# A change to a kernel

A Trainium2 kernel in Tile. Each change is traced through the code before it is run; then its result is given, and at the end why.

## The inputs

The reference program's inputs, by name, type and shape:

~~~text
x: float32 [4, 1024, 256]
ctx_768: float32 [4, 77, 192]
mask_BxS2_bk0: bool [4, 77]
g_xattn: float32 [2]
g_ffn: float32 [2]
L0_xattn_ln_x_g: float32 [192]
L0_xattn_ln_x_b: float32 [192]
L0_xattn_ln_l_g: float32 [256]
L0_xattn_ln_l_b: float32 [256]
L0_xattn_qn_g: float32 [64]
L0_xattn_kn_g: float32 [64]
L0_xattn_Wq: float32 [256, 256]
L0_xattn_Wkv: float32 [512, 192]
L0_xattn_Wlkv: float32 [512, 256]
L0_xattn_Wo: float32 [256, 256]
L0_xattn_bo: float32 [256]
L0_ffn_Wr: float32 [256, 64]
L0_ffn_br: float32 [64]
L0_ffn_Wup: float32 [64, 256, 64]
L0_ffn_bup: float32 [64, 64]
L0_ffn_Wgate: float32 [64, 256, 64]
L0_ffn_bgate: float32 [64, 64]
L0_ffn_Wdown: float32 [64, 64, 256]
L0_ffn_bdown: float32 [64, 256]
L1_xattn_Wq: float32 [256, 1024]
L1_xattn_Wk: float32 [192, 1024]
L1_xattn_Wv: float32 [192, 1024]
L1_xattn_Wo: float32 [1024, 256]
L1_xattn_bo: float32 [256]
L1_ffn_clip_x: float32 [1]
L1_ffn_clip_down: float32 [1]
L1_ffn_w_gate: float32 [704, 256]
L1_ffn_w_up: float32 [704, 256]
L1_ffn_w_down: float32 [256, 704]
~~~

## The kernel

This version passes the check below. Parts that the changes do not touch are left out, as marked.

~~~python
from contextlib import ExitStack
import concourse.bass as bass
import concourse.tile as tile
from concourse import mybir
from concourse.masks import make_identity
from concourse._compat import with_exitstack
F32 = mybir.dt.float32
F32R = mybir.dt.float32r
BF16 = mybir.dt.bfloat16
I32 = mybir.dt.int32
U8 = mybir.dt.uint8
AF = mybir.ActivationFunctionType
ALU = mybir.AluOpType
AX = mybir.AxisListType
PSUM = bass.MemoryType.PSUM
DRAM = bass.MemoryType.DRAM
B, S, D = 4, 1024, 256
T = B * S
NC = 77
DC = 192
H0, DH = 4, 64
E, HE = 64, 64
EPS = 1e-5
# ... lines 24 to 26 left out
LAG = 3
PROJ = 12
DIV = 7
# ... lines 30 to 35 stand in the diff
FI = 704
FC = 6
MAGIC = 12582912.0
# ... lines 39 to 44 left out
def rsqrt_steps(nc, pool, y, v, p, n, tag):
    t = pool.tile([128, n], I32, tag=f"{tag}_i", name=f"{tag}_i")
    a = pool.tile([128, n], F32, tag=f"{tag}_a", name=f"{tag}_a")
    hv = pool.tile([128, n], F32, tag=f"{tag}_h", name=f"{tag}_h")
    nc.vector.tensor_scalar(t[:p], v.bitcast(I32), 1, None, op0=ALU.logical_shift_right)
    yield
    nc.vector.tensor_scalar(y.bitcast(I32), t[:p], -1.0, float(0x5F3759DF), op0=ALU.mult, op1=ALU.add)
    yield
    nc.vector.tensor_scalar(hv[:p], v, -0.5, None, op0=ALU.mult)
    for _ in range(3):
        yield
        nc.vector.tensor_tensor(a[:p], y, y, ALU.mult)
        yield
        nc.vector.tensor_tensor(a[:p], a[:p], hv[:p], ALU.mult)
        yield
        nc.vector.scalar_tensor_tensor(y, a[:p], 1.5, y, ALU.add, ALU.mult)
def rsqrt(*args):
    for _ in rsqrt_steps(*args):
# ... lines 63 to 68 left out
def setup(nc, tc, ctx, a):
    s = Env()
    s.a, s.tc = a, tc
    cp = ctx.enter_context(tc.tile_pool(name="const", bufs=1, reuse_waits="tile"))
    s.cp = cp
    s.ident = cp.tile([128, 128], F32, name="ident")
# ... lines 75 to 83 left out
    s.gt = cp.tile([128, 4], F32, name="gt")
# ... lines 85 to 89 left out
    nc.scalar.activation(s.sig, cl, AF.Tanh, scale=0.5)
# ... lines 91 to 97 left out
    s.br = cp.tile([128, E], F32, name="br")
# ... lines 99 to 101 left out
    s.a_d = nc.dram_tensor("a_dram", [B, D, NK], F32, kind="Internal").ap()
    s.b_d = nc.dram_tensor("b_dram", [B, NK, D], F32, kind="Internal").ap()
# ... lines 104 to 107 left out
    s.wdd = nc.dram_tensor("wdd_dram", [128, FC, D], BF16, kind="Internal").ap()
# ... lines 109 to 111 left out
    s.sd = nc.dram_tensor("s_dram", [2, E, T - S], F32, kind="Internal").ap()
# ... lines 113 to 116 left out
def bound(nc, tc, s):
    with tc.tile_pool(name="bound", bufs=1, reuse_waits="tile") as pool:
# ... lines 119 to 131 left out
    NT = B * NC
    lo_engine = nc.gpsimd if busy else nc.vector
    copies = (nc.scalar.copy, nc.scalar.copy if busy else nc.vector.tensor_copy)
    def parts(raw, p, n, tag, name, bufs=bufs):
        hi = pool.tile([128, n], F32R, tag=tag + "h", name=f"{name}_h", bufs=bufs)
        lo = pool.tile([128, n], F32R, tag=tag + "l", name=f"{name}_l", bufs=bufs)
# ... lines 138 to 141 left out
        raw = pool.tile([128, D], F32, tag="raw", name=f"{name}_raw", bufs=bufs)
        nc.sync.dma_start(raw, src)
        hl = pool.tile([128, D], F32R, tag=name[:2], name=f"{name}_hl", bufs=bufs)
# ... lines 145 to 151 left out
        raw = stage(f"craw{c}_{heads[0]}")[:, 0:NT]
        nc.sync.dma_start(raw[:p], a["ctxT"][o:o + p, :])
        cx.append(parts(raw[:p], p, NT, f"cx{c}", f"cx{c}_{heads[0]}", 1))
    def weights(n, h):
        out = []
        both = pool.tile([128, 2, 2, 64], F32, tag="raw", name=f"w{n}{h}_raw", bufs=bufs)
        for c, (o, p) in enumerate(((0, 128), (128, 64))):
            raw = both[:, c]
            nc.sync.dma_start(raw[:p], a["w" + n + "1"][o:o + p, h * 64:(h + 1) * 64].unsqueeze(1).broadcast_to([p, 2, 64]))
            out.append(parts(raw[:p].rearrange("p t d -> p (t d)"), p, 128, "wkv", f"w{n}{h}{c}", 2))
        return out
# ... lines 163 to 171 left out
        hi = pool.tile([128, NT], F32R, tag=n + "th", name=f"{n}t{h}_h", bufs=bufs)
        lo = pool.tile([128, NT], F32R, tag=n + "tl", name=f"{n}t{h}_l", bufs=bufs)
# ... lines 174 to 207 left out
    src, xa = [src[h] for h in halves], [xa[h] for h in halves]
    bs = sm.tile([128, 8, 6], F32, tag="ln1bs", name=f"ln1bs{b}")
    mv = sm.tile([128, 8, 2], F32, tag="ln1mv", name=f"ln1mv{b}")
# ... lines 211 to 243 left out
    mx = sm.tile([128, 8], F32, tag="mx", name=f"mx{b}")
# ... lines 245 to 253 left out
        pt = pm(f"st{b}{half}")
# ... lines 255 to 259 left out
def phase_a(nc, tc, s, shift):
    a = s.a
    slot = int(shift)
    gcol = s.gcol if shift else s.gcol0
    with ExitStack() as ctx:
        wp = ctx.enter_context(tc.tile_pool(name="a_w", bufs=1, reuse_waits="tile"))
        sp = ctx.enter_context(tc.tile_pool(name="a_s", bufs=1, reuse_waits="tile"))
        sm = ctx.enter_context(tc.tile_pool(name="a_m", bufs=2, reuse_waits="tile"))
        kq = [ctx.enter_context(tc.tile_pool(name="a_kq", bufs=1, reuse_waits="tile"))]
        turns = dict.fromkeys(RING, 0)
        ps_m = ctx.enter_context(tc.tile_pool(name="ps_m", bufs=3, reuse_waits="tile", space=PSUM))
# ... lines 271 to 277 left out
        def tmp(name, bufs=4):
            return sp.tile([128, 512], F32, tag="tmp", name=name, bufs=bufs)
        XT, XS = {}, {}
        def fetch(b, j):
            xt = XT[b, j] = sp.tile([128, 2, D], F32, tag="xt", name=f"xt{b}{j}", bufs=2)
            t0 = b * 8 + j * 2
            nc.sync.dma_start(xt, a["x"][t0 * 128:t0 * 128 + 256, :].rearrange("(t p) d -> p t d", p=128))
        def stats(b, j, v):
            bs = sm.tile([128, 2, 6], F32, tag="bs", name=f"bs{b}{j}")
            mv = sm.tile([128, 2, 2], F32, tag="xmv", name=f"mv{b}{j}", bufs=3)
            for i in range(2):
                nc.vector.bn_stats(bs[:, i], XT[b, j][:, i])
                nc.vector.bn_aggr(mv[:, i], bs[:, i])
            nc.vector.tensor_scalar(v, mv[:, :, 1:2].squeeze(2), 1.0 + EPS, EPS * EPS, op0=ALU.mult, op1=ALU.add)
            return mv
        fetch(0, 0)
        fetch(0, 1)
        xv = sm.tile([128, 2], F32, name="xv")
# ... lines 296 to 468 left out
        with ExitStack() as c0:
            st = c0.enter_context(tc.tile_pool(name="a_st", bufs=1, reuse_waits="tile"))
# ... lines 471 to 474 left out
            else:
                p0 = c0.enter_context(tc.tile_pool(name="p_0", bufs=1, reuse_waits="tile"))
                pp = c0.enter_context(tc.tile_pool(name="p_ps", bufs=5, reuse_waits="tile", space=PSUM))
# ... lines 478 to 485 left out
        kq.append(ctx.enter_context(tc.tile_pool(name="a_kq2", bufs=1, reuse_waits="tile")))
        pp = ctx.enter_context(tc.tile_pool(name="a_p", bufs=4, reuse_waits="tile"))
        ps_s = ctx.enter_context(tc.tile_pool(name="ps_s", bufs=3, reuse_waits="tile", space=PSUM))
        ps_o = ctx.enter_context(tc.tile_pool(name="ps_o", bufs=2, reuse_waits="tile", space=PSUM))
# ... lines 490 to 492 left out
        def rows(b, half):
            return s.x1d[slot, b * S + half * 512:b * S + half * 512 + 512, :].rearrange("(t p) d -> p t d", p=128)
        XA, OHL, PO, MX = {}, {}, {}, {}
# ... lines 496 to 516 left out
            mx = pp.tile([128, 512], F32, tag="mx", name=f"mx{b}{h}{half}", bufs=1)
# ... lines 518 to 540 left out
            (nc.gpsimd if LO[c] == "P" else nc.vector).tensor_tensor(el[:n], e[:n], eh.bitcast(F32)[:n], ALU.subtract)
# ... lines 542 to 596 left out
        late, pend = [], []
# ... lines 598 to 663 left out
    src, k = sc, 2
# ... lines 665 to 692 left out
    src = dst
# ... lines 694 to 703 left out
        src = dst
# ... lines 705 to 707 left out
def select(nc, tc, s, pool, psp):
# ... lines 709 to 713 left out
    bufs = [pool.tile([128, 2048], F32, name=f"sel_b{i}") for i in range(3)]
# ... lines 715 to 717 left out
    G = 32
    small = {}
    def sm(name, n, dt=F32):
# ... lines 721 to 745 left out
    gt, eq = sm("gt", G), sm("eq", G)
    ct = sm("ct", 2)
    nc.vector.tensor_scalar(gt, gs, th, None, op0=ALU.is_gt)
# ... lines 749 to 786 left out
    lo = sm("lo", 4)
# ... lines 788 to 803 left out
def phase_b(nc, tc, s, ctx):
    a = s.a
    s.fsd = nc.dram_tensor("fs_dram", [E, T], F32, kind="Internal").ap()
    s.hd = nc.dram_tensor("h_dram", [NE, 128, T], F32, kind="Internal").ap()
    NP = E // 2
    xrp = ctx.enter_context(tc.tile_pool(name="xres", bufs=1, reuse_waits="tile"))
    s.xr = [xrp.tile([128, 8, D], F32, name=f"xr{b}") for b in range(B)]
# ... lines 811 to 816 stand in the diff
        tp = cb.enter_context(tc.tile_pool(name="b_t", bufs=3, reuse_waits="tile"))
        psu = cb.enter_context(tc.tile_pool(name="psu", bufs=2, reuse_waits="tile", space=PSUM))
        bu = xp.tile([128, NP], F32, name="bu")
        bg = xp.tile([128, NP], F32, name="bg")
# ... lines 821 to 841 stand in the diff
                ps = psu.tile([128, 512], F32, tag=t, name=f"ps{t}{p}_{k}")
                for c in range(2):
                    mm3(nc, ps, (w[j][0][:, c], w[j][1][:, c]), (xt[k][0][:, c], xt[k][1][:, c]), c == 0, c == 1)
                out.append(ps)
            return out
        with ExitStack() as ce:
# ... lines 848 to 855 stand in the diff
                    nc.scalar.copy(hi[:, c], raw)
                    (nc.vector if k < 6 else nc.gpsimd).tensor_tensor(lo[:, c], raw, hi.bitcast(F32)[:, c], ALU.subtract)
                xt.append((hi, lo))
            w = {}
            def early(p, k):
                if p not in w:
                    w[p] = ugw(p)
                pu, pg = hidden(p, k, w[p])
                sg = tp.tile([128, 512], F32, tag="sg", name=f"sg{p}_{k}")
# ... lines 865 to 870 left out
            with tc.tile_pool(name="b_f", bufs=1, reuse_waits="tile") as fp:
# ... lines 872 to 892 left out
            sp = ce.enter_context(tc.tile_pool(name="sel", bufs=1, reuse_waits="tile"))
            p0 = ce.enter_context(tc.tile_pool(name="p_1", bufs=1, reuse_waits="tile"))
            psp = ce.enter_context(tc.tile_pool(name="p_ps", bufs=2, reuse_waits="tile", space=PSUM))
# ... lines 896 to 904 left out
            for _ in fill:
                pass
# ... lines 907 to 913 stand in the diff
        def scaled(p, k, w):
            f = fs_of(p, k)
# ... lines 916 to 918 left out
            else:
                pu, pg = hidden(p, k, w)
                sg = tp.tile([128, 512], F32, tag="sg", name=f"sg{p}_{k}")
# ... lines 922 to 925 left out
        def parts(t, n):
            hi = hp.tile([128, 512], F32R, tag="hh", name=f"hh{n}")
            lo = hp.tile([128, 512], F32R, tag="hl", name=f"hl{n}")
# ... lines 929 to 931 left out
        def down(k, hs, ws, more=None):
            po = psd.tile([128, 4, D], F32, tag="d", name=f"pd{k}_{ws[0][0].name}")
            for t in range(4):
                w = slice(t * 128, (t + 1) * 128)
# ... lines 936 to 947 stand in the diff
            for k in range(8):
                for i in range(4):
                    jobs.append((g * 4 + i, k, True, i == 3))
# ... lines 951 to 968 stand in the diff
                if last:
                    whole.append((n + 2, k, hs[fresh]))
                    hs[fresh] = []
            if whole and whole[0][0] <= n or n == len(jobs) + 2:
# ... lines 973 to 982 stand in the diff
    ones = pool.tile([128, 128], F32, name="ones128")
    nc.gpsimd.memset(ones, 1.0)
# ... lines 985 to 987 left out
    jobs = [(n, d, c) for n, d in (("w_gate", s.wgd), ("w_up", s.wud)) for c in range(FC)] + [("w_down", s.wdd, c) for c in range(2)]
# ... lines 989 to 991 left out
        raw = pool.tile([128, w], F32, tag=f"qr{w}", name=f"{n}{c}_r", bufs=2 if w == D else 1)
        nc.sync.dma_start(raw[:p], a[n][c * 128:c * 128 + p, :])
        return raw, p, w
    raw = load(jobs[0][0], 0)
    for i, (n, d, c) in enumerate(jobs):
        yield
        (r, p, w), raw = raw, load(jobs[i + 1][0], jobs[i + 1][2]) if i + 1 < len(jobs) else None
        if n == "w_down":
            sw = pool.tile([128, 1], F32, tag="sd", name=f"wd{c}_s", bufs=2)
        else:
# ... lines 1002 to 1008 stand in the diff
        nc.gpsimd.tensor_scalar(r[:p], r[:p], MAGIC - 128.0, MAGIC + 127.0, op0=ALU.max, op1=ALU.min)
        nc.gpsimd.tensor_scalar(q[:p], r[:p], -MAGIC, 1.0, op0=ALU.add, op1=ALU.mult)
# ... lines 1011 to 1022 left out
                nc.sync.dma_start(d[:x, (o + k) // 128, c * 128:c * 128 + p], o2[:x, k:k + p])
        if n == "w_down":
            dg = pool.tile([128, 128], F32, tag="dg", name=f"dg{c}", bufs=1)
# ... lines 1026 to 1118 stand in the diff
            pl = ps_s.tile([128, 3, 512], F32, tag="s", name=f"sim{i}")
            for j, (h, n) in enumerate(HB):
                m = slice(h * NC, (h + n) * NC)
# ... lines 1122 to 1124 left out
            mx = sm.tile([128, H1], F32, tag="mx", name=f"mx{i}", bufs=4)
            p = P[i] = sp.tile([128, H1, NC], F32, tag="p", name=f"p{i}", bufs=3)
            pf = p.rearrange("p h n -> p (h n)")
            w = 6 * NC
            nc.scalar.copy(pf[:, 0:2 * w].rearrange("p (j n) -> p j n", n=w), pl[:, 0:2, 0:w])
# ... lines 1130 to 1136 stand in the diff
            sr = sm.tile([128, H1], F32, tag="sr", name=f"sr{i}", bufs=4)
# ... lines 1138 to 1144 stand in the diff
            for q in range(3):
                pt = ps_m.tile([128, 512], F32, tag="m", name=f"pt{i}_{q}")
# ... lines 1147 to 1162 left out
        def values(i):
            Bm = AB[i // 8][1]
            po = ps_o.tile([128, 512], F32, tag="o", name=f"o{i}")
            for kc, (ph, pw, r) in enumerate(PT.pop(i)):
# ... lines 1167 to 1206 stand in the diff
                exps(i - 1)
# ... lines 1208 to 1240 stand in the diff
    return sc
def phase_d(nc, tc, s):
# ... lines 1243 to 1249 stand in the diff
        s.swd = dp.tile([128, D], F32, name="swd")
        nc.sync.dma_start(s.wgT, s.wgd)
# ... lines 1252 to 1257 left out
        sx = act_scale(nc, s, dp, zm, s.sig[:, 0:1], "sx")
        sg = dp.tile([128, FC], F32, name="sg")
        su = dp.tile([128, FC], F32, name="su")
        nc.vector.tensor_scalar(sg, s.swg, sx[:, 0:1], None, op0=ALU.mult)
# ... lines 1262 to 1275 stand in the diff
                for j in range(2):
# ... lines 1277 to 1308 stand in the diff
    s = setup(nc, tc, ctx, a)
    s.out = out
    s.slot = bound(nc, tc, s)
    with tc.If(s.slot != 0):
        phase_a(nc, tc, s, True)
    with order(tc, ORDER["a"]):
        phase_a(nc, tc, s, False)
# ... lines 1316 to 1326 stand in the diff
    import numpy as np
    f = np.ascontiguousarray
# ... lines 1329 to 1382 left out
~~~

## The check

Each version is built for the chip and then run in the instruction-level simulator with its race detector on. The run must end, and the outputs must be finite and agree with the reference within bounds. A version can fail by a data race, a semaphore race, a deadlock, NaN or inf, wrong values, a read of memory that it has not written, or a refusal by the build. The simulator fills memory that was never written with NaN and refuses most reads of bytes that still belong to an earlier tile. Tile gives a tile its slot at its first write; tiles of one tag take their slots in the order in which the code first writes them, while other ready work may be reordered; a deadlock over slots is found when the kernel is built. The race detector takes semaphore waits and drains, with what follows from them, as order. Queue order serves between TensorE's matmuls and transposes, except in the row-tile case below; on another engine it does not order a compute instruction's write after an earlier compute instruction's read, whatever the distance. It also counts as data races, when nothing orders them, two engines on one PSUM bank and 32-partition quadrant, reads included; two matmuls from different row tiles of one tiling mode into one bank and quadrant; and two Pool instructions in which different Q7 cores both read or both write the same 16 partitions, the cores being counted from each operand's start partition. A wait on an engine's compute instruction covers its earlier compute instructions. Most reads of SBUF or PSUM bytes last written under another tensor's name are refused, padding included.

## Change 1, to the kernel above

~~~diff
--- before.py
+++ after.py
@@ -30,6 +30,8 @@
 VW = 5 * DH + 8
 PFIRST = 4
 LO = "DPDDPDDPD"
+DPOOL = (1, 4)
+DLAG = 2
 H1 = 16
 NK = H1 * NC
 NKC = (NK + 127) // 128
@@ -811,6 +813,7 @@
     one = bass.ds(s.slot, 1)
     def load_xr(b):
         nc.sync.dma_start(s.xr[b], s.x1d[one, b * S:(b + 1) * S, :].rearrange("o (t p) d -> p (o t) d", p=128))
+    second = s.second = Second(nc, tc, s)
     with ExitStack() as cb:
         xp = cb.enter_context(tc.tile_pool(name="b_x", bufs=1, reuse_waits="tile"))
         wp = cb.enter_context(tc.tile_pool(name="b_w", bufs=6, reuse_waits="tile"))
@@ -821,21 +824,20 @@
         nc.sync.dma_start(bu, a["bup"])
         nc.sync.dma_start(bg, a["bgate"])
         xt = []
-        def weights(src, shape, n, scale=None):
+        def weights(pool, src, shape, n, nb, scale=None):
             raw = tp.tile([128] + shape, F32, tag="wraw", name=f"{n}_raw", bufs=4)
             nc.sync.dma_start(raw, src)
-            nb = 8 if n[:2] == "wd" else 5
-            hi = wp.tile([128] + shape, F32R, tag=n[:2] + "h", name=f"{n}_h", bufs=nb)
-            lo = wp.tile([128] + shape, F32R, tag=n[:2] + "l", name=f"{n}_l", bufs=nb)
+            hi = pool.tile([128] + shape, F32R, tag=n[:2] + "h", name=f"{n}_h", bufs=nb)
+            lo = pool.tile([128] + shape, F32R, tag=n[:2] + "l", name=f"{n}_l", bufs=nb)
             if scale is not None:
                 nc.scalar.activation(raw, raw, AF.Copy, scale=scale)
             nc.scalar.copy(hi, raw)
             nc.gpsimd.tensor_tensor(lo, raw, hi.bitcast(F32), ALU.subtract)
             return hi, lo
         def ugw(p):
-            return [weights(a[n][:, p * 128:(p + 1) * 128].rearrange("(c p) n -> p c n", p=128), [2, 128], f"{t}{p}") for n, t in (("wup", "wu"), ("wgate", "wg"))]
+            return [weights(wp, a[n][:, p * 128:(p + 1) * 128].rearrange("(c p) n -> p c n", p=128), [2, 128], f"{t}{p}", 5) for n, t in (("wup", "wu"), ("wgate", "wg"))]
         def dw(p):
-            return weights(a["wdown"][p * 128:(p + 1) * 128, :], [D], f"wd{p}", s.gt[:, 2:3])
+            return weights(hp, a["wdown"][p * 128:(p + 1) * 128, :], [D], f"wd{p}", 8, s.gt[:, 2:3])
         def hidden(p, k, w):
             out = []
             for j, t in enumerate("ug"):
@@ -848,8 +850,10 @@
             psm = ce.enter_context(tc.tile_pool(name="psm", bufs=2, reuse_waits="tile", space=PSUM))
             def load(k):
                 src = s.xtd[one, :, k * 512:(k + 1) * 512].squeeze(0) if k < 6 else s.xt3d[:, (k - 6) * 512:(k - 5) * 512]
-                hi = xp.tile([128, 2, 512], F32R, name=f"xh{k}")
-                lo = xp.tile([128, 2, 512], F32R, name=f"xl{k}")
+                if k < 4:
+                    hi, lo = (second.slot(0, k, t, f"x{t}{k}")[:, 0:1024].rearrange("p (c n) -> p c n", c=2) for t in "hl")
+                else:
+                    hi, lo = (xp.tile([128, 2, 512], F32R, name=f"x{t}{k}") for t in "hl")
                 for c in range(2):
                     raw = tp.tile([128, 512], F32, tag="g", name=f"xraw{k}{c}")
                     nc.sync.dma_start(raw, src[c * 128:(c + 1) * 128])
@@ -907,7 +911,7 @@
         hp = cb.enter_context(tc.tile_pool(name="b_h", bufs=6, reuse_waits="tile"))
         psd = cb.enter_context(tc.tile_pool(name="psd", bufs=2, reuse_waits="tile", space=PSUM))
         def fs_of(p, k):
-            f = hp.tile([128, 512], F32, tag="f", name=f"f{p}_{k}", bufs=4)
+            f = hp.tile([128, 512], F32, tag="f", name=f"f{p}_{k}", bufs=3)
             for h in range(2):
                 nc.sync.dma_start(f[h * 64:(h + 1) * 64], s.fsd[2 * p + h:2 * p + h + 1, k * 512:(k + 1) * 512].broadcast_to([64, 512]))
             return f
@@ -936,12 +940,17 @@
                 for i, (h, wd) in enumerate(zip(hs, ws)):
                     mm3(nc, po[:, t], (h[0][:, w], h[1][:, w]), wd, i == 0, i == len(hs) - 1 and more is None)
                 if more is not None:
-                    nc.tensor.matmul(po[:, t], more[0][:, w], more[1], start=False, stop=True)
+                    for i in range(2):
+                        nc.tensor.matmul(po[:, t], more[:, w], bd[i], start=False, stop=i == 1)
             xv = s.xr[k // 2][:, k % 2 * 4:k % 2 * 4 + 4]
             nc.vector.tensor_tensor(xv, po, xv, ALU.add)
-        bd = xp.tile([E, D], F32, name="bd")
-        nc.sync.dma_start(bd, a["bdown"])
-        nc.vector.tensor_scalar(bd, bd, s.gt[:E, 2:3], None, op0=ALU.mult)
+        braw = tp.tile([128, D], F32, tag="sg", name="bd_raw")
+        bd = [hp.tile([128, D], F32R, name=f"bd{i}", bufs=1) for i in range(2)]
+        for i in range(2):
+            nc.sync.dma_start(braw[i * 64:i * 64 + 64], a["bdown"])
+        nc.scalar.activation(braw, braw, AF.Copy, scale=s.gt[:, 2:3])
+        nc.scalar.copy(bd[0], braw)
+        nc.vector.tensor_tensor(bd[1], braw, bd[0].bitcast(F32), ALU.subtract)
         ngs = NE // 4
         jobs = []
         for g in range(ngs, NP // 4):
@@ -951,18 +960,22 @@
                     gs = g - ngs - 1
                     if 0 <= gs < ngs:
                         jobs.append((gs * 4 + i, k, False, i % 2 == 1))
-        qp = cb.enter_context(tc.tile_pool(name="b_q", bufs=1, reuse_waits="tile"))
+        cq = ExitStack()
+        qp = cq.enter_context(tc.tile_pool(name="b_q", bufs=1, reuse_waits="tile"))
         quant = quant_weights(nc, s, qp, lambda n: psu.tile([128, 512], F32, tag="u", name=n))
         ws, hs = {}, {True: [], False: []}
-        ready, whole = [], []
+        ready, whole, begin = [], [], iter(())
         for n in range(len(jobs) + 3):
             if n < len(jobs):
                 p, k, fresh, last = jobs[n]
                 if k == 0:
                     ws[p] = (ugw(p) if fresh else []) + [dw(p)]
                 ready.append((p, k, fresh, last, scaled(p, k, ws[p] if fresh else None)))
-            if n > 32 and n % 2:
-                next(quant, None)
+            if quant and n > 32 and n % 2:
+                if next(quant, True):
+                    quant = None
+                    cq.close()
+                    second.st = cb.enter_context(tc.tile_pool(name="b_raw", bufs=3, reuse_waits="tile"))
             if 0 <= n - 1 < len(jobs):
                 p, k, fresh, last, t = ready.pop(0)
                 hs[fresh].append((p, parts(t, f"{p}_{k}")))
@@ -973,10 +986,25 @@
                 for _, k, h in whole if n == len(jobs) + 2 else [whole.pop(0)]:
                     more = None
                     if h[0][0] == NP - 4:
-                        f = hp.tile([E, 512], F32, tag="fs", name=f"fs{k}", bufs=2)
-                        nc.sync.dma_start(f, s.fsd[:, k * 512:(k + 1) * 512])
-                        more = (f, bd)
+                        f = hp.tile([128, 512], F32, tag="f", name=f"fs{k}", bufs=3)
+                        for i in range(2):
+                            nc.sync.dma_start(f[i * 64:i * 64 + 64], s.fsd[:, k * 512:(k + 1) * 512])
+                        more = tp.tile([128, 512], F32R, tag="sg", name=f"fsp{k}")
+                        nc.scalar.copy(more, f)
+                        nc.vector.tensor_tensor(more[64:128], f[64:128], more.bitcast(F32)[64:128], ALU.subtract)
                     down(k, [x for _, x in h], [ws[p][-1] for p, _ in h], more)
+                    if h[0][0] == NP - 4 and k == 1:
+                        begin = second.begin(lambda n: psu.tile([128, 512], F32, tag="u", name=n))
+            for _ in range(2):
+                next(begin, None)
+            if n < len(jobs) and jobs[n][0] >= NP - 4:
+                p, k = jobs[n][:2]
+                if p < NP - 2 and k < 4:
+                    second.fetch(0, k, p - NP + 4)
+                elif p == NP - 2 and 0 < k < 5:
+                    second.take(0, k - 1, 0)
+                elif p == NP - 1 and 0 < k < 5:
+                    second.take(0, k - 1, 1)
 def quant_weights(nc, s, pool, pt):
     a = s.a
     idb = pool.tile([128, 128], BF16, name="idb")
@@ -1002,7 +1030,7 @@
             sw = (s.swg if n == "w_gate" else s.swu)[:p, c:c + 1]
         nc.vector.tensor_reduce(sw, r[:p], AX.X, ALU.max, apply_absolute_value=True)
         nc.vector.tensor_scalar(sw, sw, 1.0 / 127.0, None, op0=ALU.mult)
-        inv = pool.tile([128, 1], F32, tag="inv", name=f"{n}{c}_i", bufs=2)
+        inv = pool.tile([128, 1], F32, tag="inv", name=f"{n}{c}_i", bufs=1)
         nc.vector.reciprocal(inv[:p], sw)
         q = pool.tile([128, w], BF16, tag=f"wq{w}", name=f"{n}{c}_q", bufs=2 if w == D else 1)
         nc.gpsimd.tensor_scalar(r[:p], r[:p], inv[:p], MAGIC, op0=ALU.mult, op1=ALU.add)
@@ -1026,93 +1054,125 @@
             nc.vector.tensor_scalar(dg, s.ident, sw, None, op0=ALU.mult)
             t = pt(f"sd{c}")
             nc.tensor.matmul(t[:, 0:128], ones, dg, start=True, stop=True)
-            sd = pool.tile([128, 128], F32, tag="dg2", name=f"dgs{c}", bufs=1)
+            sd = pool.tile([128, 128], F32, tag="dg", name=f"dgs{c}", bufs=1)
             nc.vector.tensor_scalar(sd, t[:, 0:128], s.gt[:, 3:4], None, op0=ALU.mult)
             nc.sync.dma_start(s.swdd[:, c * 128:(c + 1) * 128], sd)
-def phase_c(nc, tc, s):
-    a = s.a
-    HB = ((0, 6), (6, 6), (12, 4))
-    NT = T // 128
-    with ExitStack() as cc:
-        st = cc.enter_context(tc.tile_pool(name="c_st", bufs=1, reuse_waits="tile"))
-        ab = [cc.enter_context(tc.tile_pool(name=f"c_ab{i}", bufs=1, reuse_waits="tile")) for i in range(2)]
-        sp = cc.enter_context(tc.tile_pool(name="c_sp", bufs=2, reuse_waits="tile"))
-        sm = cc.enter_context(tc.tile_pool(name="c_sm", bufs=2, reuse_waits="tile"))
-        ps_s = cc.enter_context(tc.tile_pool(name="c_pss", bufs=1, reuse_waits="tile", space=PSUM))
-        ps_m = cc.enter_context(tc.tile_pool(name="c_psm", bufs=3, reuse_waits="tile", space=PSUM))
-        ps_o = cc.enter_context(tc.tile_pool(name="c_pso", bufs=1, reuse_waits="tile", space=PSUM))
-        ps_t = cc.enter_context(tc.tile_pool(name="c_pst", bufs=1, reuse_waits="tile", space=PSUM))
-        AB, LN, LN3, Y, YT, P, PT, Z, RAW = {}, {}, {}, {}, {}, {}, {}, {}, {}
-        def rows(i):
-            return s.xr[i // 8][:, i % 8]
-        def fetch(b, part):
+class Second:
+    def __init__(self, nc, tc, s):
+        self.nc, self.tc, self.s = nc, tc, s
+        self.ctx = ExitStack()
+        self.ab = [self.pool("c_ab0", 1)]
+        self.yp = self.pool("c_y", 2)
+        self.sm = self.pool("c_sm", 2)
+        self.chains = []
+        self.AB, self.LN, self.Y, self.YT, self.RAW, self.PARTS = {}, {}, {}, {}, {}, {}
+    def pool(self, name, bufs, **kw):
+        return self.ctx.enter_context(self.tc.tile_pool(name=name, bufs=bufs, reuse_waits="tile", **kw))
+    def rows(self, i):
+        return self.s.xr[i // 8][:, i % 8]
+    def slot(self, b, part, which, name):
+        return self.ab[b % 2].tile([128, 1280], F32R, tag=f"{which}{part}", name=name)
+    def fetch(self, b, part, piece):
+        nc, s = self.nc, self.s
+        raw = self.st.tile([128, 768], F32, tag="raw", name=f"raw{b}{part}{piece}")
+        if part < 2:
+            n = NK // 2
+            nc.sync.dma_start(raw[:, :n], s.a_d[b, part * 128:(part + 1) * 128, piece * n:piece * n + n])
+        else:
+            c0 = (part - 2) * 5 + piece * 3
+            n = min(NKC, c0 + 3 - piece) - c0
+            full = min(n, NK // 128 - c0)
+            v = raw.rearrange("p (c d) -> p c d", d=D)
+            nc.sync.dma_start(v[:, :full], s.b_d[b, c0 * 128:(c0 + full) * 128, :].rearrange("(c p) d -> p c d", p=128))
+            if full < n:
+                nc.gpsimd.memset(v[64:128, full], 0.0)
+                nc.sync.dma_start(v[:NK % 128, full], s.b_d[b, NK - NK % 128:NK, :])
+            n *= D
+        self.RAW[b, part, piece] = raw, n
+    def take(self, b, part, piece):
+        nc = self.nc
+        raw, n = self.RAW.pop((b, part, piece))
+        if piece == 0:
+            self.PARTS[b, part] = [self.slot(b, part, t, f"{t}{b}{part}") for t in "hl"]
+        hi, lo = self.PARTS[b, part]
+        o = piece * (NK // 2 if part < 2 else 768)
+        w = slice(o, o + n)
+        nc.scalar.copy(hi[:, w], raw[:, :n])
+        nc.gpsimd.tensor_tensor(lo[:, w], raw[:, :n], hi.bitcast(F32)[:, w], ALU.subtract)
+        if piece:
+            A, Bm = self.AB.setdefault(b, ([], []))
             if part < 2:
-                c = part
-                raw = st.tile([128, NK], F32, tag="raw", name=f"ar{b}{c}")
-                nc.sync.dma_start(raw, s.a_d[b, c * 128:(c + 1) * 128, :])
+                A.append((hi, lo))
             else:
-                q = part - 2
-                raw = st.tile([128, 5, D], F32, tag="raw", name=f"br{b}{q}")
-                full = 5 - q
-                nc.sync.dma_start(raw[:, :full], s.b_d[b, q * 640:q * 640 + full * 128, :].rearrange("(c p) d -> p c d", p=128))
-                if q:
-                    nc.gpsimd.memset(raw[64:128, 4], 0.0)
-                    nc.sync.dma_start(raw[:NK - 1152, 4], s.b_d[b, 1152:NK, :])
-                raw = raw.rearrange("p c d -> p (c d)")
-            RAW[b, part] = raw, [ab[b % 2].tile([128, 1280], F32R, tag=f"{t}{part}", name=f"{t}{b}{part}") for t in "hl"]
-        def take(b, part, piece):
-            raw, (hi, lo) = RAW[b, part]
-            n = NK if part < 2 else 1280
-            w = slice(piece * 640, min(n, piece * 640 + 640))
-            nc.scalar.copy(hi[:, w], raw[:, w])
-            nc.gpsimd.tensor_tensor(lo[:, w], raw[:, w], hi.bitcast(F32)[:, w], ALU.subtract)
-            if piece:
-                A, Bm = AB.setdefault(b, ([], []))
-                if part < 2:
-                    A.append((hi, lo))
-                else:
-                    Bm += [(hi[:, i * 256:i * 256 + 256], lo[:, i * 256:i * 256 + 256]) for i in range(5)]
-        def stats(D_, g, n, i, tag):
-            if g not in D_:
-                D_[g] = sm.tile([128, n, 6], F32, tag=f"{tag}bs", name=f"{tag}bs{g}"), sm.tile([128, n, 2], F32, tag=f"{tag}mv", name=f"{tag}mv{g}")
-            bs, mv = D_[g]
-            nc.vector.bn_stats(bs[:, i], rows(g * n + i))
-            step()
-            nc.vector.bn_aggr(mv[:, i], bs[:, i])
-        def scales(D_, g, n, tag):
-            mv = D_[g][1]
-            v = sm.tile([128, n], F32, tag=f"{tag}v", name=f"{tag}v{g}")
-            r = sm.tile([128, n], F32, tag=f"{tag}r", name=f"{tag}r{g}")
-            m = sm.tile([128, n], F32, tag=f"{tag}n", name=f"{tag}n{g}")
-            D_[g] = r, m
-            nc.vector.tensor_scalar(v, mv[:, :, 1:2].squeeze(2), EPS, None, op0=ALU.add)
+                Bm += [(hi[:, i * 256:i * 256 + 256], lo[:, i * 256:i * 256 + 256]) for i in range(5)]
+    def step(self):
+        if self.chains and next(self.chains[0][1], True):
+            self.chains.pop(0)
+    def need(self, key):
+        while any(c[0] == key for c in self.chains):
+            self.step()
+    def stats(self, D_, g, n, i, tag):
+        nc, sm = self.nc, self.sm
+        if g not in D_:
+            D_[g] = sm.tile([128, 8, 6], F32, tag=f"{tag}bs", name=f"{tag}bs{g}")[:, 0:n], sm.tile([128, 8, 2], F32, tag=f"{tag}mv", name=f"{tag}mv{g}")[:, 0:n]
+        bs, mv = D_[g]
+        nc.vector.bn_stats(bs[:, i], self.rows(g + i))
+        self.step()
+        nc.vector.bn_aggr(mv[:, i], bs[:, i])
+    def scales(self, D_, g, n, tag):
+        nc, sm = self.nc, self.sm
+        mv = D_[g][1]
+        v, r, m = (sm.tile([128, 8], F32, tag=f"{tag}{x}", name=f"{tag}{x}{g}")[:, 0:n] for x in "vrn")
+        D_[g] = r, m
+        nc.vector.tensor_scalar(v, mv[:, :, 1:2].squeeze(2), EPS, None, op0=ALU.add)
+        yield
+        yield from rsqrt_steps(nc, sm, r, v, 128, n, f"{tag}{n}")
+        yield
+        nc.vector.scalar_tensor_tensor(m, mv[:, :, 0:1].squeeze(2), -1.0, r, ALU.mult, ALU.mult)
+    def normal(self, i):
+        self.need(("ln2", i // 8 * 8))
+        r, m = self.LN[i // 8 * 8]
+        y = self.Y[i] = self.yp.tile([128, D], F32, tag="y", name=f"y{i}")
+        self.nc.scalar.activation(y, self.rows(i), AF.Identity, scale=r[:, i % 8:i % 8 + 1], bias=m[:, i % 8:i % 8 + 1])
+    def queries(self, i, pt):
+        nc = self.nc
+        y = self.Y.pop(i)
+        for c in range(2):
+            nc.tensor.transpose(pt[:, c * 128:(c + 1) * 128], y[:, c * 128:(c + 1) * 128], self.s.ident)
+        yh = self.yp.tile([128, 256], F32R, tag="yh", name=f"yh{i}")
+        yl = self.yp.tile([128, 256], F32R, tag="yl", name=f"yl{i}")
+        nc.scalar.copy(yh, pt[:, 0:256])
+        nc.vector.tensor_tensor(yl, pt[:, 0:256], yh.bitcast(F32), ALU.subtract)
+        self.step()
+        self.YT[i] = yh, yl
+    def begin(self, pt):
+        for j in range(8):
+            self.stats(self.LN, 0, 8, j, "ln2")
             yield
-            yield from rsqrt_steps(nc, sm, r, v, 128, n, tag)
+        yield from self.scales(self.LN, 0, 8, "ln2")
+        for i in range(2):
             yield
-            nc.vector.scalar_tensor_tensor(m, mv[:, :, 0:1].squeeze(2), -1.0, r, ALU.mult, ALU.mult)
-        chains = []
-        def step():
-            if chains and next(chains[0][1], True):
-                chains.pop(0)
-        def need(key):
-            while any(c[0] == key for c in chains):
-                step()
-        def normal(i):
-            need(("ln2", i // 8))
-            r, m = LN[i // 8]
-            y = Y[i] = sp.tile([128, D], F32, tag="y", name=f"y{i}")
-            nc.scalar.activation(y, rows(i), AF.Identity, scale=r[:, i % 8:i % 8 + 1], bias=m[:, i % 8:i % 8 + 1])
+            self.normal(i)
+        for i in range(2):
+            yield
+            self.queries(i, pt(f"yt{i}"))
+    def run(self):
+        nc, s, a = self.nc, self.s, self.s.a
+        sm = self.sm = self.pool("c_sm3", 2)
+        HB = ((0, 6), (6, 6), (12, 4))
+        NT = T // 128
+        self.st = self.pool("c_st", 2)
+        self.ab.append(self.pool("c_ab1", 1))
+        sp = self.pool("c_sp", 2)
+        ps_s = self.pool("c_pss", 1, space=PSUM)
+        ps_m = self.pool("c_psm", 3, space=PSUM)
+        ps_o = self.pool("c_pso", 1, space=PSUM)
+        ps_t = self.pool("c_pst", 1, space=PSUM)
+        AB, LN, YT = self.AB, self.LN, self.YT
+        LN3, P, PT, Z = {}, {}, {}, {}
+        rows, step, stats, scales = self.rows, self.step, self.stats, self.scales
         def queries(i):
-            y = Y.pop(i)
-            pt = ps_t.tile([128, 512], F32, tag="t", name=f"yt{i}")
-            for c in range(2):
-                nc.tensor.transpose(pt[:, c * 128:(c + 1) * 128], y[:, c * 128:(c + 1) * 128], s.ident)
-            yh = sp.tile([128, 256], F32R, tag="yh", name=f"yh{i}")
-            yl = sp.tile([128, 256], F32R, tag="yl", name=f"yl{i}")
-            nc.scalar.copy(yh, pt[:, 0:256])
-            nc.vector.tensor_tensor(yl, pt[:, 0:256], yh.bitcast(F32), ALU.subtract)
-            step()
-            YT[i] = yh, yl
+            self.queries(i, ps_t.tile([128, 512], F32, tag="t", name=f"yt{i}"))
         def logits(i):
             A = AB[i // 8][0]
             yh, yl = YT.pop(i)
@@ -1130,7 +1190,7 @@
             nc.scalar.copy(pf[:, 2 * w:], pl[:, 2, 0:4 * NC])
             nc.vector.tensor_reduce(mx, p, AX.X, ALU.max)
             step()
-            nc.gpsimd.tensor_tensor(p, p, mx.unsqueeze(2).broadcast_to([128, H1, NC]), ALU.subtract)
+            (nc.gpsimd if i < NT - 1 else nc.vector).tensor_tensor(p, p, mx.unsqueeze(2).broadcast_to([128, H1, NC]), ALU.subtract)
         def exps(i):
             p = P[i]
             nc.scalar.activation(p, p, AF.Exp)
@@ -1138,7 +1198,7 @@
             nc.vector.tensor_reduce(sr, p, AX.X, ALU.add)
             step()
             nc.vector.reciprocal(sr, sr)
-            nc.gpsimd.tensor_tensor(p, p, sr.unsqueeze(2).broadcast_to([128, H1, NC]), ALU.mult)
+            (nc.gpsimd if i < NT - 1 else nc.vector).tensor_tensor(p, p, sr.unsqueeze(2).broadcast_to([128, H1, NC]), ALU.mult)
         def turn(i):
             pf = P.pop(i).rearrange("p h n -> p (h n)")
             PT[i] = []
@@ -1167,40 +1227,30 @@
                 mm3(nc, po[:, 0:256], (ph, pw), (Bm[kc][0][:r], Bm[kc][1][:r]), kc == 0, kc == NKC - 1)
             nc.vector.tensor_tensor(rows(i), po[:, 0:256], rows(i), ALU.add)
             step()
-        def zs(g, u):
-            need(("ln3", g))
+        def group(i):
+            return (i // 4 * 4, 4) if i < NT - 4 else (i // 2 * 2, 2)
+        def zs(q):
+            g, n = group(q * 2)
+            self.need(("ln3", g))
             r, m = LN3[g]
+            for i in range(q * 2, q * 2 + 2):
+                z = Z[i] = sp.tile([128, D], F32, tag="z", name=f"z{i}")
+                nc.scalar.activation(z, rows(i), AF.Identity, scale=r[:, i - g:i - g + 1], bias=m[:, i - g:i - g + 1])
+        def ztr(q):
+            zt = ps_t.tile([128, 512], F32, tag="t", name=f"zt{q}")
             for v in range(2):
-                j = u * 2 + v
-                z = Z[g * 4 + j] = sp.tile([128, D], F32, tag="z", name=f"z{g}{j}")
-                nc.scalar.activation(z, rows(g * 4 + j), AF.Identity, scale=r[:, j:j + 1], bias=m[:, j:j + 1])
-        def ztr(g, u):
-            zt = ps_t.tile([128, 512], F32, tag="t", name=f"zt{g}{u}")
-            for v in range(2):
-                z = Z.pop(g * 4 + u * 2 + v)
+                z = Z.pop(q * 2 + v)
                 for c in range(2):
                     nc.tensor.transpose(zt[:, c * 256 + v * 128:c * 256 + v * 128 + 128], z[:, c * 128:(c + 1) * 128], s.ident)
-            k = g * 2 + u
-            nc.scalar.copy(s.zT[:, :, k * 256:(k + 1) * 256], zt.rearrange("p (c n) -> p c n", c=2))
-            nc.vector.tensor_reduce(s.zmax[:, k:k + 1], zt, AX.X, ALU.max, apply_absolute_value=True)
+            nc.scalar.copy(s.zT[:, :, q * 256:(q + 1) * 256], zt.rearrange("p (c n) -> p c n", c=2))
+            nc.vector.tensor_reduce(s.zmax[:, q:q + 1], zt, AX.X, ALU.max, apply_absolute_value=True)
         bo = sp.tile([128, D], F32, name="bo1", bufs=1)
         nc.sync.dma_start(bo, a["bo1"].broadcast_to([128, D]))
         nc.vector.tensor_scalar(bo, bo, s.gt[:, 1:2], None, op0=ALU.mult)
-        for part in range(4):
-            fetch(0, part)
-            for piece in range(2):
-                take(0, part, piece)
-        for j in range(8):
-            stats(LN, 0, 8, j, "ln2")
-        for _ in scales(LN, 0, 8, "ln2"):
-            pass
-        for i in range(2):
-            normal(i)
-            queries(i)
         for i in range(NT + 8):
             b, t = divmod(i, 8)
-            if b + 1 < B and t % 2 == 0:
-                fetch(b + 1, t // 2)
+            if b + 1 < B:
+                self.fetch(b + 1, t // 2, t % 2)
             if 0 <= i - 2 < NT:
                 turn(i - 2)
             if 0 <= i - 1 < NT:
@@ -1208,33 +1258,33 @@
             if i < NT:
                 logits(i)
                 nc.gpsimd.tensor_tensor(rows(i), rows(i), bo, ALU.add)
-            if i >= 8 and i % 2 == 0:
-                g, u = divmod((i - 8) // 2, 2)
-                if g < NT // 4:
-                    zs(g, u)
+            if i >= 8 and i % 2 == 0 and i - 8 < NT:
+                zs((i - 8) // 2)
             if i + 2 < NT:
-                normal(i + 2)
+                self.normal(i + 2)
             if b + 1 < B:
-                take(b + 1, t // 2, t % 2)
-            if i >= 9 and i % 2:
-                g, u = divmod((i - 9) // 2, 2)
-                if g < NT // 4:
-                    ztr(g, u)
+                self.take(b + 1, t // 2, t % 2)
+            if i >= 9 and i % 2 and i - 9 < NT:
+                ztr((i - 9) // 2)
             if 0 <= i - 2 < NT:
                 values(i - 2)
-                stats(LN3, (i - 2) // 4, 4, (i - 2) % 4, "ln3")
+                g, n = group(i - 2)
+                stats(LN3, g, n, i - 2 - g, "ln3")
             if i + 2 < NT:
                 queries(i + 2)
             if b + 1 < B and t < 4:
                 for j in range(2):
-                    stats(LN, b + 1, 8, t * 2 + j, "ln2")
+                    stats(LN, (b + 1) * 8, 8, t * 2 + j, "ln2")
                 if t == 3:
-                    chains.append((("ln2", b + 1), scales(LN, b + 1, 8, "ln2")))
-            if 0 <= i - 2 < NT and (i - 2) % 4 == 3:
-                chains.append((("ln3", (i - 2) // 4), scales(LN3, (i - 2) // 4, 4, "ln3")))
+                    self.chains.append((("ln2", (b + 1) * 8), scales(LN, (b + 1) * 8, 8, "ln2")))
+            if 0 <= i - 2 < NT and i - 2 == g + n - 1:
+                self.chains.append((("ln3", g), scales(LN3, g, n, "ln3")))
+                if i - 2 == NT - 1:
+                    self.need(("ln3", g))
+        self.ctx.close()
 def act_scale(nc, s, pool, mx, clip, name):
     g = pool.tile([128, 2], F32, name=f"{name}_g")
-    nc.gpsimd.partition_all_reduce(g[:, 0:1], mx, 128, bass.bass_isa.ReduceOp.max)
+    s.reduced = nc.gpsimd.partition_all_reduce(g[:, 0:1], mx, 128, bass.bass_isa.ReduceOp.max)
     sc = pool.tile([128, 2], F32, name=f"{name}_s")
     nc.vector.scalar_tensor_tensor(sc[:, 0:1], g[:, 0:1], clip, s.c127, ALU.mult, ALU.mult)
     nc.vector.reciprocal(sc[:, 1:2], sc[:, 0:1])
@@ -1243,7 +1293,8 @@
     with ExitStack() as ctx:
         dp = ctx.enter_context(tc.tile_pool(name="d_1", bufs=1, reuse_waits="tile"))
         sp = ctx.enter_context(tc.tile_pool(name="d_2", bufs=2, reuse_waits="tile"))
-        pp = ctx.enter_context(tc.tile_pool(name="d_ps", bufs=2, reuse_waits="tile", space=PSUM))
+        cp = ExitStack()
+        pp = cp.enter_context(tc.tile_pool(name="d_ps", bufs=4, reuse_waits="tile", space=PSUM))
         s.wgT = dp.tile([128, 2, FI], BF16, name="wgT")
         s.wuT = dp.tile([128, 2, FI], BF16, name="wuT")
         s.wdT = dp.tile([128, FC, D], BF16, name="wdT")
@@ -1262,14 +1313,31 @@
         nc.vector.tensor_scalar(su, s.swu, sx[:, 0:1], None, op0=ALU.mult)
         h = dp.tile([128, 8, FC, 512], F32, name="h")
         hm = dp.tile([128, 8, FC], F32, name="hm")
-        nc.vector.memset(hm, 0.0)
+        with tc.issue_after(s.reduced.ins if hasattr(s.reduced, "ins") else s.reduced):
+            nc.gpsimd.memset(hm, 0.0)
+            nc.gpsimd.memset(h[64:128, :, 5], 0.0)
+        rows = [min(128, FI - c * 128) for c in range(FC)]
+        ZQ = {}
+        def quantise(k):
+            zi = sp.tile([128, 2, 512], mybir.dt.int8, tag="zi", name=f"zi{k}")
+            zq = ZQ[k] = sp.tile([128, 2, 512], BF16, tag="zq", name=f"zq{k}")
+            z = s.zT[:, :, k * 512:(k + 1) * 512]
+            if k:
+                nc.scalar.activation(zi, z, AF.Copy, scale=sx[:, 1:2])
+                nc.scalar.copy(zq, zi)
+            else:
+                for c in range(2):
+                    nc.vector.tensor_scalar(zi[:, c], z[:, c], sx[:, 1:2], None, op0=ALU.mult)
+                    nc.vector.tensor_copy(zq[:, c], zi[:, c])
+        def largest(k, c):
+            p = rows[c]
+            nc.vector.tensor_reduce(hm[:p, k, c:c + 1], h[:p, k, c], AX.X, ALU.max, apply_absolute_value=True)
+        quantise(0)
+        late = []
         for k in range(8):
-            zi = sp.tile([128, 2, 512], mybir.dt.int8, tag="zi", name=f"zi{k}")
-            zq = sp.tile([128, 2, 512], BF16, tag="zq", name=f"zq{k}")
-            nc.vector.tensor_scalar(zi, s.zT[:, :, k * 512:(k + 1) * 512], sx[:, 1:2], None, op0=ALU.mult)
-            nc.vector.tensor_copy(zq, zi)
+            zq = ZQ.pop(k)
             for c in range(FC):
-                p = min(128, FI - c * 128)
+                p = rows[c]
                 m = slice(c * 128, c * 128 + p)
                 pg = pp.tile([128, 512], F32, tag="g", name=f"fg{k}{c}")
                 pu = pp.tile([128, 512], F32, tag="u", name=f"fu{k}{c}")
@@ -1277,32 +1345,56 @@
                     nc.tensor.matmul(pg[:p], s.wgT[:, j, m], zq[:, j], start=j == 0, stop=j == 1)
                 for j in range(2):
                     nc.tensor.matmul(pu[:p], s.wuT[:, j, m], zq[:, j], start=j == 0, stop=j == 1)
-                sl = sp.tile([128, 512], F32, tag="sl", name=f"sl{k}{c}")
+                sl = sp.tile([128, 512], F32, tag="sl", name=f"sl{k}{c}", bufs=4)
                 nc.scalar.activation(sl[:p], pg[:p], AF.Silu, scale=sg[:p, c:c + 1])
-                nc.vector.scalar_tensor_tensor(h[:p, k, c], pu[:p], su[:p, c:c + 1], sl[:p], ALU.mult, ALU.mult)
-                nc.vector.tensor_reduce(hm[:p, k, c:c + 1], h[:p, k, c], AX.X, ALU.max, apply_absolute_value=True)
+                if c in DPOOL:
+                    u = sp.tile([128, 512], F32, tag="us", name=f"us{k}{c}")
+                    nc.scalar.activation(u[:p], pu[:p], AF.Copy, scale=su[:p, c:c + 1])
+                    nc.gpsimd.tensor_tensor(h[:p, k, c], u[:p], sl[:p], ALU.mult)
+                else:
+                    nc.vector.scalar_tensor_tensor(h[:p, k, c], pu[:p], su[:p, c:c + 1], sl[:p], ALU.mult, ALU.mult)
+                late.append((k, c))
+                while len(late) > (DLAG if k < 7 or c < 5 else 0):
+                    largest(*late.pop(0))
+                if c == 0 and k < 7:
+                    quantise(k + 1)
+        cp.close()
+        pp = ctx.enter_context(tc.tile_pool(name="d_po", bufs=8, reuse_waits="tile", space=PSUM))
+        s.zctx.close()
+        ep = s.zctx.enter_context(tc.tile_pool(name="d_3", bufs=3, reuse_waits="tile", side="right"))
         hx = dp.tile([128, 1], F32, name="hx")
         nc.vector.tensor_reduce(hx, hm.rearrange("p k c -> p (k c)"), AX.X, ALU.max)
         sh = act_scale(nc, s, dp, hx, s.sig[:, 1:2], "sh")
         rs = dp.tile([128, D], F32, name="rs")
-        nc.vector.tensor_scalar(rs, s.swd, sh[:, 0:1], None, op0=ALU.mult)
+        PO = {}
+        def output(k, t):
+            po = PO.pop((k, t))
+            o = ep.tile([128, 2, D], F32, tag="ot", name=f"ot{k}{t}", bufs=2)
+            nc.vector.tensor_tensor(o, po.rearrange("p (t d) -> p t d", d=D), rs.unsqueeze(1).broadcast_to([128, 2, D]), ALU.mult)
+            xv = s.xr[k // 2][:, k % 2 * 4 + t * 2:k % 2 * 4 + t * 2 + 2]
+            (nc.gpsimd if k < 7 else nc.vector).tensor_tensor(xv, xv, o, ALU.add)
+            u = k * 4 + t * 2
+            nc.sync.dma_start(s.out[u * 128:u * 128 + 256, :].rearrange("(t p) d -> p t d", p=128), xv)
         for k in range(8):
-            hi = sp.tile([128, FC, 512], mybir.dt.int8, tag="hi", name=f"hi{k}", bufs=2)
-            hq = sp.tile([128, FC, 512], BF16, tag="hq", name=f"hq{k}", bufs=2)
-            nc.vector.tensor_scalar(hi[:, 0:5], h[:, k, 0:5], sh[:, 1:2], None, op0=ALU.mult)
-            nc.vector.tensor_scalar(hi[:64, 5], h[:64, k, 5], sh[:64, 1:2], None, op0=ALU.mult)
-            nc.scalar.copy(hq[:, 0:5], hi[:, 0:5])
-            nc.scalar.copy(hq[:64, 5], hi[:64, 5])
-            xv = s.xr[k // 2][:, k % 2 * 4:k % 2 * 4 + 4]
-            for t in range(4):
-                po = pp.tile([128, 512], F32, tag="o", name=f"fo{k}{t}")
-                for c in range(FC):
-                    p = min(128, FI - c * 128)
-                    nc.tensor.matmul(po[:, 0:256], hq[:p, c, t * 128:(t + 1) * 128], s.wdT[:p, c], start=c == 0, stop=c == FC - 1)
-                o = sp.tile([128, D], F32, tag="ot", name=f"ot{k}{t}")
-                nc.vector.tensor_tensor(o, po[:, 0:256], rs, ALU.mult)
-                nc.gpsimd.tensor_tensor(xv[:, t], xv[:, t], o, ALU.add)
-            nc.sync.dma_start(s.out[k * 512:(k + 1) * 512, :].rearrange("(t p) d -> p t d", p=128), xv)
+            hi = ep.tile([128, FC, 512], mybir.dt.int8, tag="hi", name=f"hi{k}")
+            hq = ep.tile([128, FC, 512], BF16, tag="hq", name=f"hq{k}")
+            for c in range(0, FC, 2 if k else 1):
+                m = slice(c, c + 2 if k else c + 1)
+                nc.vector.tensor_scalar(hi[:, m], h[:, k, m], sh[:, 1:2], None, op0=ALU.mult)
+                nc.scalar.copy(hq[:, m], hi[:, m])
+            if k == 0:
+                nc.vector.tensor_scalar(rs, s.swd, sh[:, 0:1], None, op0=ALU.mult)
+            for t in range(2):
+                po = PO[k, t] = pp.tile([128, 512], F32, tag="o", name=f"fo{k}{t}")
+                for j in range(2):
+                    w = slice((t * 2 + j) * 128, (t * 2 + j + 1) * 128)
+                    for c in range(FC):
+                        p = rows[c]
+                        nc.tensor.matmul(po[:, j * 256:(j + 1) * 256], hq[:p, c, w], s.wdT[:p, c], start=c == 0, stop=c == FC - 1)
+                if k:
+                    output(k - 1, t)
+        for t in range(2):
+            output(7, t)
 @with_exitstack
 def tile_kernel(ctx: ExitStack, tc: tile.TileContext, a, out):
     nc = tc.nc
@@ -1316,11 +1408,12 @@
     phase_b(nc, tc, s, ctx)
     phase_cd(nc, tc, s, ctx)
 def phase_cd(nc, tc, s, ctx):
-    zp = ctx.enter_context(tc.tile_pool(name="zp", bufs=1, reuse_waits="tile", side="right"))
+    s.zctx = ctx.enter_context(ExitStack())
+    zp = s.zctx.enter_context(tc.tile_pool(name="zp", bufs=1, reuse_waits="tile", side="right"))
     s.zT = zp.tile([128, 2, T], F32, name="zT")
     s.zmax = zp.tile([128, 16], F32, name="zmax")
     with order(tc, ORDER["c"]):
-        phase_c(nc, tc, s)
+        s.second.run()
     with order(tc, ORDER["d"]):
         phase_d(nc, tc, s)
 def layout(i):
~~~

### Trace

1. The diff, hunk by hunk.
 - Constants `DPOOL`, `DLAG`.
 - Phase b makes `Second`, with pools `c_ab0`, `c_y`, `c_sm` opened below `cb`.
 - `weights` takes a pool; the wd tags move from `wp` to `hp`.
 - `load(k)` for k<4 writes into `c_ab0` slots (tags h0..h3, l0..l3).
 - Tag `f` goes from 4 buffers to 3 and now also holds `fs{k}`.
 - `bd` becomes two F32R [128,256] tiles; `more` becomes one F32R [128,512] tile in tag `sg`.
 - `b_q` closes once `quant` ends, and `b_raw` (3 buffers) opens.
 - `begin`, `fetch` and `take` run in the tail of the job loop.
 - Quantisation: `inv` gets one buffer, and `dg` and `dgs` share a tag.
 - `phase_c` becomes `run`, with half-size raw pieces, variable LN3 groups and the last tile's subtract and multiply on Vector.
 - Phase d: PSUM pools 4+4 then 8, Pool products, Pool memsets, delayed maxima, and `d_3` in the place of `zp`.

2. Raw pieces. NK=1232 and NKC=10. For parts 0 and 1, n=616 and the slices are 0:616 and 616:1232. For part 2, piece 0 has c0=0, n=3; piece 1 has c0=3, n=min(10,5)-3=2. For part 3, c0=5, n=3, then c0=8, n=2, full=min(2,1)=1, so chunk 9 takes the memset of partitions 64..127 and the DMA of 80 rows from row 1152. Every one of the 128 rows is written. `take` writes 0:768 and 768:1280. A's columns 1232..1279 stay unwritten, and `logits` stops at 16*77=1232. Closed.

3. Can `take(0, k-1, ...)` overwrite `xt[k-1]` too early? The last group has p=28..31 inside each k. `hidden(31, k-1)` is traced at that job; `take(0, k-1, 0)` comes at (30, k), three jobs later. Jobs that are not fresh pass `None` weights. The tile h{k-1} is a later tile of the same tag, so its first write waits for the release of `xh{k-1}`. Closed by that release.

4. Does `b_raw` with 3 buffers lock up? At k=0, (28,0) and (29,0) fetch two pieces. At k=1, two more are fetched before `take(0,0,0)`, so the fourth live piece, at (29,1), has no slot. Its DMA waits for the scalar copy and Pool subtract of `take(0,0,0)`, traced one job later. Those need only the first DMA and slot h0/l0, whose readers ended at (31,0). Neither needs the fourth piece, so no cycle forms. A middle trip at k=3 repeats this; k=4 only takes.

5. Is `second.st` set before (28,0)? Only groups 0..7 exist; if every stored group is replayed, the 32 p values times 8 k give 256 jobs, and the last group starts at 224. `next(quant, True)` is called at odd n from 33 to 223, 96 times. A plain `yield` gives None and the end gives True, so the test works. The printed generator yields once for each of 14 weights; further yields would be in left-out lines.

6. Is `begin` complete by the end, and does it read finished rows? It starts when `down(1)` of the last group has been traced; `whole` is first in, first out, so `down(0)` is too. Rows 0..7 of `xr[0]` are then final. Job (31,1) is n=231, so the entry drains near n=234. There are 8 yields from stats, 1+11+1 from `scales`, and 4 more: 25. From 234 to 258 there are 50 calls. Closed by the count.

7. The bias product. Both halves of `f` hold the same 64 rows. `more` gets the rounded value everywhere, then Vector writes f minus it into 64..127, with both inputs starting at partition 64. `bd[0]` and `bd[1]` are the high and low parts, duplicated. The sum is (hi+lo)(bhi+blo), as intended. `start=False` continues each t's group, and the next t's `start` in that bank comes only after the former group stops. The Trainium skill's PSUM page says a first matmul clears bits over the bank, not data; the finished columns survive. Closed.

8. LN3 groups and slots. Below row 28 groups hold four rows, then (28,2) and (30,2). Tags have 2 buffers. r30 is forced at i=33 by `need`, while r24 is still to be read by `zs(13)` at i=34. Is that a cycle? r30 waits for the two activations of `zs(13)`. These read r24, m24, rows 26 and 27 (written at i=28 and 29) and z slots freed by `ztr(12)`, traced before r30. Nothing there needs r30, so Vector waits and then goes on. `ORDER["c"]` is left out; the printed dependencies form no cycle. `zs(15)` at i=38 finds LN3[30], and `ztr(15)` runs at i=39, inside range(40).

9. New names in `run`. YT[0] and YT[1] come from `begin`, and AB[0] is full after (31,4). LN[0] lives in `c_sm`, while later groups use `c_sm3`. The [128,8] tiles are read only through their 0:n slices. Batch 1 goes to `ab[1]`. The PSUM pools are 3+3+1+1=8 banks, opened after `psu` and `psd` close. No unwritten read follows.

10. Phase d, first half. Tags g and u with 4 buffers each make 8 banks. Pool products read `u` and `sl`, both SBUF, so the ban on Pool in PSUM is kept. `h[64:128, :, 5]` is zeroed by Pool and nothing else writes it; Vector writes `h[:64, k, 5]`. Do Pool cores clash? By the check's rule the memset starting at 64 and the Pool writes starting at 0 put different cores on partitions 64..127, so these pairs need order, although the memset touches bytes of `h` that no other Pool instruction there reads or writes. Earlier Pool writes to that space reach the memset through `zmax` and the reduction in front of it. `largest` reads only `rows[c]` partitions, `hm` is zeroed elsewhere, and the last c flushes `late`.

11. `quantise(k)` for k≥1 writes int8 from ScalarE with scale `sx[:,1:2]`. If the clip is below 1, values exceed 127 and saturation matters. The Trainium skill does not say how either engine narrows to int8. This is a residual risk for wrong values, with no line showing a difference.

12. Phase d, second half. zT's last read is `quantise(7)`, traced at k=6, before `s.zctx.close()`. `d_3` holds 3*(3072+6144)+2*2048=31744 bytes against zT's 32768. `hi` and `hq` are written in all six chunks, including the zeroed half of chunk 5. Each `po` holds two groups in one bank in turn, and `output` reads it after both. `output(k-1, t)` covers k=0..6, and the closing loop covers 7. `o` takes one PSUM input and one SBUF input. Closed.

13. Quantisation tags. `dgs` needs the slot of `dg`, whose last reader is the matmul that makes `t`; `dgs` reads `t` anyway. Single-buffered `inv` only delays. Space in phase b grows by 8 KiB for slots and about 7 for `c_y` and `c_sm`, less 6 from `f` and `fs`; wd leaves the earlier peak. The total cannot be formed from the printed lines.

14. Weighing. No step reached a failure. The riskiest access is the write of h{k-1} over `xh{k-1}` while phase b still runs, closed by the tag's release after `hidden(31, k-1)`. The late slots in steps 4 and 8 only wait. What remains is the int8 output on ScalarE and the unseen space total. The forecast is a pass.

Verdict before the run: it passes the check (chance of passing: 70 in 100).

### Result

The version passed the check.

## Why change 1 passed

A near version was refused by the build:

~~~text
ValueError: Not enough space for pool "d_2" with 40 kb per partition, max_allocated=0 in MemoryType.SB. There was 34.71875 kb per partition left
  Pool allocated at kernel.py:1295
  line 1468, in kernel: tile_kernel(tc, args, out)
~~~

From that version to this one (the hunks that bear on the fault; 12 others are left out):

~~~diff
--- before.py
+++ after.py
@@ -1353,10 +1355,12 @@
                     nc.vector.scalar_tensor_tensor(h[:p, k, c], pu[:p], su[:p, c:c + 1], sl[:p], ALU.mult, ALU.mult)
                 late.append((k, c))
-                if len(late) > 2:
+                while len(late) > (DLAG if k < 7 or c < 5 else 0):
                     largest(*late.pop(0))
                 if c == 0 and k < 7:
                     quantise(k + 1)
-        for x in late:
-            largest(*x)
+        cp.close()
+        pp = ctx.enter_context(tc.tile_pool(name="d_po", bufs=8, reuse_waits="tile", space=PSUM))
+        s.zctx.close()
+        ep = s.zctx.enter_context(tc.tile_pool(name="d_3", bufs=3, reuse_waits="tile", side="right"))
         hx = dp.tile([128, 1], F32, name="hx")
         nc.vector.tensor_reduce(hx, hm.rearrange("p k c -> p (k c)"), AX.X, ALU.max)
@@ -1366,13 +1370,13 @@
         def output(k, t):
             po = PO.pop((k, t))
-            o = sp.tile([128, 2, D], F32, tag="ot", name=f"ot{k}{t}")
+            o = ep.tile([128, 2, D], F32, tag="ot", name=f"ot{k}{t}", bufs=2)
             nc.vector.tensor_tensor(o, po.rearrange("p (t d) -> p t d", d=D), rs.unsqueeze(1).broadcast_to([128, 2, D]), ALU.mult)
             xv = s.xr[k // 2][:, k % 2 * 4 + t * 2:k % 2 * 4 + t * 2 + 2]
-            nc.gpsimd.tensor_tensor(xv, xv, o, ALU.add)
+            (nc.gpsimd if k < 7 else nc.vector).tensor_tensor(xv, xv, o, ALU.add)
             u = k * 4 + t * 2
             nc.sync.dma_start(s.out[u * 128:u * 128 + 256, :].rearrange("(t p) d -> p t d", p=128), xv)
         for k in range(8):
-            hi = sp.tile([128, FC, 512], mybir.dt.int8, tag="hi", name=f"hi{k}")
-            hq = sp.tile([128, FC, 512], BF16, tag="hq", name=f"hq{k}")
+            hi = ep.tile([128, FC, 512], mybir.dt.int8, tag="hi", name=f"hi{k}")
+            hq = ep.tile([128, FC, 512], BF16, tag="hq", name=f"hq{k}")
             for c in range(0, FC, 2 if k else 1):
                 m = slice(c, c + 2 if k else c + 1)
@@ -1405,5 +1409,6 @@
     phase_cd(nc, tc, s, ctx)
 def phase_cd(nc, tc, s, ctx):
-    zp = ctx.enter_context(tc.tile_pool(name="zp", bufs=1, reuse_waits="tile", side="right"))
+    s.zctx = ctx.enter_context(ExitStack())
+    zp = s.zctx.enter_context(tc.tile_pool(name="zp", bufs=1, reuse_waits="tile", side="right"))
     s.zT = zp.tile([128, 2, T], F32, name="zT")
     s.zmax = zp.tile([128, 16], F32, name="zmax")
~~~

The place where the near version was refused is SBUF in phase d. The near version kept every working tile of `d_2` open beside `zp`. Counted from its printed lines and, for `zi`, `zq`, `sl` and `us`, from those of the passing version: `zi` 2×1024, `zq` 2×2048, `sl` 4×2048, `us` 2×2048, `hi` 2×3072, `hq` 2×6144 and `ot` 2×2048 bytes make 40960, the message's 40 kb against 34.71875 kb left.

In the passing version `hi`, `hq` and `ot` come from `ep`, so `d_2` keeps 2048+4096+8192+4096=18432 bytes, 18 KiB. `ep` opens only after `s.zctx.close()`, on the same right side that `zT` held. It needs 3×(3072+6144)+2×2048=31744 bytes, less than the 32768 of `zT` alone.

Closing `zp` there is sound: `zT` is last read by `quantise(7)`, traced at k=6, and no printed line of phase d reads `zmax`; `act_scale` takes `zm`, which is made in left-out lines at the start. The pools carry `reuse_waits="tile"`, and the passing run shows no race on the reused bytes.

The kernel before the change also kept these tiles in `d_2`, but with two `sl`, no `us` and half-size `ot`: 30720 bytes, under that figure. The rule is a capacity limit per partition over pools open together; it comes from the message.

The trace in hindsight. The forecast was right. Step 12 decided the phase d part: the last read of `zT` precedes `s.zctx.close()`, and 31744 against 32768 bytes recounts correctly. The trace never summed `d_2`, printed in full at 18432 bytes, which is where the near version was refused; step 13 looked only at phase b. The count of 25 yields in 50 calls and zs(13) at i=34 also recount. The 96 of step 5 is the number of odd n at which `quant` may be called; the calls stop once it ends and `quant` is None. Step 5 rested on left-out yields, step 8 on the left-out `ORDER["c"]`, step 13 on an unseen total. The result settles, for the simulator, the int8 doubt of step 11, the slots of steps 4 and 8 and the space total; the chip's int8 rounding is not run.

To carry over. When a change adds or enlarges buffers in a late phase, sum each pool over the pools still open beside it. Where an earlier pool is closed to make room, check that its last read is traced before the close.
